# A change to a kernel

A Trainium2 kernel in raw Bass. Each change is traced through the code before it is run; then its result is given, and at the end why.

## The inputs

From the reference program:

~~~python
kernel_name = 'mk_conv_seq_d2_conv_nchw256_r2_c8f706'
~~~

The reference program's inputs, by name, type and shape:

~~~text
x: float32 [4, 128, 32, 32]
L0_conv_tm1_w: float32 [4, 128, 3, 3]
L0_conv_tm1_b: float32 [4]
L0_conv_tr1_w: float32 [2, 128, 3, 3]
L0_conv_tr1_b: float32 [2]
L0_conv_dcn1_w: float32 [128, 128, 3, 3]
L0_conv_bn1_g: float32 [128]
L0_conv_bn1_b: float32 [128]
L0_conv_tm2_w: float32 [4, 128, 3, 3]
L0_conv_tm2_b: float32 [4]
L0_conv_tr2_w: float32 [2, 128, 3, 3]
L0_conv_tr2_b: float32 [2]
L0_conv_dcn2_w: float32 [128, 128, 3, 3]
L0_conv_bn2_g: float32 [128]
L0_conv_bn2_b: float32 [128]
L1_conv_wq: float32 [16, 128]
L1_conv_bq: float32 [16]
L1_conv_wk: float32 [16, 128]
L1_conv_bk: float32 [16]
L1_conv_wv: float32 [128, 128]
L1_conv_bv: float32 [128]
L1_conv_gamma: float32 []
~~~

## The kernel

This version passes the check below. Parts that the changes do not touch are left out, as marked.

~~~python
import concourse.bass as bass
from concourse import mybir
from contextlib import ExitStack
def deform_resblock_attention(nc, x, tm_w, tm_b, tr_w, tr_b, dcn_w, bn_g, bn_b,
                              wq, bq, wk, bk, wv, bv, gamma, out, tables):
    f32, i32, bf16 = mybir.dt.float32, mybir.dt.int32, mybir.dt.bfloat16
    ALU, ACT, AX = mybir.AluOpType, mybir.ActivationFunctionType, mybir.AxisListType
    N, C, H, W = x.shape
    HW = H * W
    PIX = N * HW
    P = 128
    assert N * W == P and C == P
    KH = 3
    TAPS = KH * KH
    NOFF = 6
    BANK = 512
    TS = HW // P
    TROWS = P // W
    GTILES = BANK // P
    IGROUPS = TS // GTILES
    GROUPS = N * IGROUPS
    GT = TAPS * GTILES
    ITILES = IGROUPS * GT
    TILES = GROUPS * GT
    DENSE_FROM = TAPS // 2
    DENSE = [2] * GROUPS
    MOST = max(DENSE)
    GATHER = [[k for k in range(TAPS) if not DENSE_FROM <= k < DENSE_FROM + d] for d in DENSE]
    STEPS = [len(taps) for taps in GATHER]
    FIRST = [sum(STEPS[:g]) for g in range(GROUPS + 1)]
    BLOCKS = [(g, s) for g in range(GROUPS) for s in range(STEPS[g])]
    NB = len(BLOCKS)
# ... lines 33 to 38 stand in the diff
    ST_RING = 6
    SEL_RING = 3
    PARTS = 3
    HK = PARTS * W
    ROUND = 12582912.0
    REACH = P - W
    BN_EPS = 1e-5
    D = wq.shape[0]
    LAYERS = 2
    BV = LAYERS * NOFF
    GAM = BV + C
    ROWLEN = GAM + 1
# ... lines 51 to 54 left out
    with ExitStack() as ctx:
        def sb(name, shape, dt=f32):
            return ctx.enter_context(nc.sbuf_tensor(name, shape, dt))
        def sem(name):
            return ctx.enter_context(nc.semaphore(name))
        X = sb("X", [P, PIX])
        A = [sb(f"A{l}", [P, PIX]) for l in range(LAYERS)]
        XN = [X, A[1]]
        XT = sb("XT", [P, PIX // P, C])
        ZS = sb("ZS", [P, KH, TS, KH * NOFF])
        US = sb("US", [P, TS, KH, NOFF])
        OFT = sb("OFT", [P, N, TS, NOFF])
        band = sb("band", [P, KH, 2 * REACH + P])
        ident = band[:, 1, REACH:REACH + P]
        identb = sb("identb", [P, P], bf16)
        zeros = sb("zeros", [P, 4 * C])
        ones = sb("ones", [1, P])
        grid_i = sb("grid_i", [P, 2], i32)
        gridw = sb("gridw", [P, 1])
# ... lines 74 to 87 stand in the diff
        grid_w = sb("grid_w", [P, W])
        HP = sb("HP", [P, 2, MOST * GTILES, 2, PARTS, W], bf16)
        HS = sb("HS", [HK, 2, MOST, 2, BANK], bf16)
        SEL = sb("SEL", [P, QT + 1, P], bf16)
        ST = sb("ST", [P, ST_RING, BANK])
        CTD = sb("CTD", [P, BANK])
        V = sb("V", [P, V_RING, GTILES, C])
        U = sb("U", [P, V_RING, GTILES, C])
# ... lines 96 to 99 left out
        rowb = sb("rowb", [P, ROWLEN])
        bn = [sb(f"bn{l}", [P, 2]) for l in range(LAYERS)]
        stats = sb("stats", [P, GROUPS, 6])
        mv = sb("mv", [P, 2])
        nrm = sb("nrm", [P, 8])
# ... lines 105 to 114 stand in the diff
        qk_T = sb("qk_T", [P, 2, STACK])
        wv_T = sb("wv_T", [P, C])
        cols_row = sb("cols_row", [1, 6, STACK])
# ... lines 118 to 142 left out
        bank = [ctx.enter_context(nc.psum_tensor(f"bank{i}", [P, BANK], f32))[:] for i in range(2)]
        pair = [ctx.enter_context(nc.psum_tensor(f"pair{i}", [P, 2 * BANK], f32)) for i in range(3)]
# ... lines 145 to 150 left out
        conv_acc = pair[0][:, 0:BANK]
        dense_acc = pair[0][:, BANK:2 * BANK]
        hat_acc = pair[1][:, 0:BANK]
        job_acc = pair[1][:, BANK:2 * BANK]
# ... lines 155 to 160 stand in the diff
        small_in = sem("small_in")
        consts = sem("consts")
# ... lines 163 to 166 left out
        setup_cp = sem("setup_cp")
# ... lines 168 to 172 left out
        u_pe = sem("u_pe")
        u_act = sem("u_act")
        off_pe = sem("off_pe")
        off_ready = sem("off_ready")
        dve_step = sem("dve_step")
        rows_ready = sem("rows_ready")
        wgt_ready = sem("wgt_ready")
        table_out = [[sem(f"table_out{l}_{n}") for n in range(N)] for l in range(LAYERS)]
# ... lines 181 to 186 stand in the diff
        acc_cp = [sem(f"acc_cp{l}") for l in range(LAYERS)]
        acc_stats = [sem(f"acc_stats{l}") for l in range(LAYERS)]
        var_ready = sem("var_ready")
        root_ready = sem("root_ready")
        norm_ready = sem("norm_ready")
        xn_ready = sem("xn_ready")
# ... lines 193 to 215 left out
        hats_full = [sem(f"hats_full{l}") for l in range(LAYERS)]
        hats_rest = [sem(f"hats_rest{l}") for l in range(LAYERS)]
        hats_high = [sem(f"hats_high{l}") for l in range(LAYERS)]
        hats_mid = [sem(f"hats_mid{l}") for l in range(LAYERS)]
        hats_ready = [sem(f"hats_ready{l}") for l in range(LAYERS)]
        hats_turned = [sem(f"hats_turned{l}") for l in range(LAYERS)]
        hs_ready = [sem(f"hs_ready{l}") for l in range(LAYERS)]
        hx_mm = [sem(f"hx_mm{l}") for l in range(LAYERS)]
        hx_ready = [sem(f"hx_ready{l}") for l in range(LAYERS)]
        hy_mm = [sem(f"hy_mm{l}") for l in range(LAYERS)]
        st_ready = [sem(f"st_ready{l}") for l in range(LAYERS)]
# ... lines 227 to 233 stand in the diff
        MASKS = sum(p != "h" for p in Q_PARTS + K_PARTS) + (Q_PARTS + K_PARTS).count("l")
        def tile_cols(l, n, t):
            return XN[l][:, n * HW + t * P:n * HW + (t + 1) * P]
        AHEAD = 2
        TURN_AT = {n: 2 + 2 * (n - AHEAD) for n in range(AHEAD, N)}
        SUMS_AT = {n: TURN_AT[N - 1] + 2 + 3 * (n - AHEAD) for n in range(AHEAD, N)}
# ... lines 240 to 243 left out
        SUM_Y = {at + 2: n for n, at in SUMS_AT.items()}
        RELU = {at - 2: n for n, at in TURN_AT.items()}
        POSITIONS = max(SUM_Y) + 1
# ... lines 247 to 252 stand in the diff
        for g in range(GROUPS):
            assert sum(ROWS[g]) == QT * DENSE[g]
            for at, count in enumerate(ROWS[g]):
                done = sum(ROWS[g][:at])
                USED[FIRST[g] - (g > 0) + at] = [(g, y) for y in range(done, done + count)]
# ... lines 258 to 271 left out
        def casts_step(i):
            if i < 2:
                return 1, {0: "top", 1: "middle"}[i]
            g, s = BLOCKS[i]
# ... lines 276 to 281 stand in the diff
            return table(n).rearrange("r (e d c) -> (r e) d c", e=2, d=2)
        def turn_acc(n, half):
            return xt_acc[half] if n < AHEAD else job_acc
        def z_acc(n):
            return (hat_acc if n < AHEAD else job_acc)[:, 0:TS * TAPS * NOFF]
# ... lines 287 to 317 left out
        for half in range(2):
# ... lines 319 to 332 left out
        def keymax_pair(n, t):
            return pair[t % 2 if n == 0 else 0]
# ... lines 335 to 340 stand in the diff
                sp.dma_start(dcn_nat[m][:], dcn_w[m].rearrange("o c i j -> o (c i j)")).then_inc(dcnw_in[m], 16)
            def write_table(l, n):
                sp.wait_ge(xt_dve, l * N + n + 1)
                sp.wait_ge(xt_act, l * N + n + 1)
                for dy in range(2):
# ... lines 346 to 359 stand in the diff
            sp.dma_start(off_nat[1][0:4, :], tm_w[1].rearrange("o c i j -> o (c i j)")).then_inc(offw_in[1], 16)
            sp.dma_start(off_nat[1][4:6, :], tr_w[1].rearrange("o c i j -> o (c i j)")).then_inc(offw_in[1], 16)
            sp.dma_start(row[:, NOFF:NOFF + 4], tm_b[1].rearrange("(a n) -> a n", a=1)).then_inc(small_in, 16)
            sp.dma_start(row[:, NOFF + 4:NOFF + 6], tr_b[1].rearrange("(a n) -> a n", a=1)).then_inc(small_in, 16)
            for m in range(LAYERS):
                sp.dma_start(bn[m][:, 0:1], bn_g[m].rearrange("(n a) -> n a", a=1)).then_inc(small_in, 16)
                sp.dma_start(bn[m][:, 1:2], bn_b[m].rearrange("(n a) -> n a", a=1)).then_inc(small_in, 16)
            sp.dma_start(row[:, BV:BV + C], bv.rearrange("(a n) -> a n", a=1)).then_inc(small_in, 16)
            sp.dma_start(row[:, GAM:GAM + 1], gamma.rearrange("(a n) -> a n", a=1)).then_inc(small_in, 16)
            for j, b in enumerate((bq, bk)):
                sp.dma_start(cols_row[:, j, :].rearrange("a (b d) -> a b d", d=D),
                             b.rearrange("(a u d) -> a u d", a=1, u=1)
                             .broadcast_to([1, len(Q_PARTS), D])).then_inc(small_in, 16)
            for j, w in enumerate((wq, wk, wv)):
                sp.dma_start(qkv_nat[0:w.shape[0], j, :], w).then_inc(small_in, 16)
            for n in range(1, N):
                write_table(0, n)
            sp.wait_ge(turned[0], NB)
            for n in range(N):
                write_table(1, n)
            for n in range(N):
                for half in range(2):
                    sp.wait_ge(out_ready, n * 2 + half + 1)
                    sp.dma_start(out[n].rearrange("c h w -> c (h w)")[:, half * BANK:(half + 1) * BANK],
                                 OUT[:, half, :]).then_inc(out_dma[half], 16)
            for half in range(2):
                sp.wait_ge(out_dma[half], 16 * N)
        @block.gpsimd
        def _(pool):
            pool.memset(band[:], 0.0).then_inc(consts, 1)
            pool.wait_ge(consts, 1)
            for j in range(KH):
                pool.affine_select(out=band[:, j, :], in_=band[:, j, :], compare_op=ALU.not_equal, fill=1.0,
                                   base=REACH - (j - 1), pattern=[[-1, 2 * REACH + P]],
                                   channel_multiplier=1).then_inc(consts, 1)
            pool.wait_ge(consts, 1 + KH)
# ... lines 396 to 402 left out
            pool.iota(seli[:, QT, :].rearrange("p (y x) -> p y x", x=W), pattern=[[0, P // W], [1, W]], base=0,
                      channel_multiplier=0).then_inc(consts, 1)
            pool.wait_ge(consts, CONSTS)
            pool.tensor_copy(identb[:], ident).then_inc(identb_ready, 1)
            pool.wait_ge(identb_ready, 1)
            for l in range(LAYERS):
                pool.wait_ge(fill_out, 16 * FILLS)
                for i, (g, s) in enumerate(BLOCKS):
                    n = g // IGROUPS
                    if s == 0 and g % IGROUPS == 0:
                        pool.wait_ge(rows_ready, 3 * l + min(n, AHEAD) + 1)
# ... lines 414 to 416 left out
                    for r in range(GTILES):
                        if i >= UNITS:
                            pool.wait_ge(corner[l], GTILES * (i - UNITS) + r + 1)
# ... lines 420 to 425 left out
            pool.wait_ge(turned_cp[1], NB)
# ... lines 427 to 431 left out
        def _(act):
# ... lines 433 to 436 left out
            act.wait_ge(consts_dve, 2)
            act.sqrt(warm[:], ones[:, 0:1])
# ... lines 439 to 447 stand in the diff
                             z_acc(n).rearrange("p (t x j) -> p t x j", t=TS, x=KH)).then_inc(z_act, 1)
                def u_copy(n):
                    act.wait_ge(u_pe, l * N + n + 1)
                    act.copy(US[:].rearrange("p t y j -> p (t y j)"), u_acc).then_inc(u_act, 1)
                def xt_copy(n):
                    act.wait_ge(xt_pe, 2 * (l * N + n) + 2)
                    if l:
                        act.wait_ge(table_out[0][n], 16 * 2)
                    act.copy(XT[:, n * TS + 4:(n + 1) * TS, :], turn_acc(n, 1)[:]).then_inc(xt_act, 1)
                def setup(i):
                    act.wait_ge(setup_pe, i + 1)
                    if i == 0:
                        act.copy(off_T[0][:], setup_acc(i)[:, 0:TAPS * NOFF])
                        act.copy(rowb[:, 0:NOFF], setup_acc(i)[:, 128:128 + NOFF])
                    elif i < 7:
                        m, third = divmod(i - 1, 3)
                        k0, k1 = (0, 4, 8, 9)[third:third + 2]
                        act.copy(dcn_T[m][:, k0:k1, :].rearrange("p k o -> p (k o)"), setup_acc(i)[:, 0:(k1 - k0) * P])
                    else:
                        act.copy(off_T[1][:], setup_acc(i)[:, 0:TAPS * NOFF])
                        act.copy(rowb[:, NOFF:ROWLEN], setup_acc(i)[:, 128:128 + ROWLEN - NOFF])
                        act.copy(wv_T[:], setup_acc(i)[:, 384:512])
                        act.copy(cols[:], setup_acc(i)[0:STACK, 60:66])
                        for j in range(2):
                            at = 320 + j * 32
                            act.copy(qk_T[:, j, :].rearrange("p (b d) -> p b d", d=D),
                                     setup_acc(i)[:, at:at + D].unsqueeze(1).broadcast_to([P, len(Q_PARTS), D]))
                    act.drain().then_inc(setup_cp, 1)
                if l:
                    act.wait_ge(norm_ready, 1)
# ... lines 478 to 498 stand in the diff
                    for r in rows:
                        tile = block_tile(i) + r
                        act.wait_ge(gathered[i % UNITS][r], gathers(l, i))
                        act.activation(V[:, i % V_RING, r, :], G[:, i % UNITS, r, 0:C], ACT.Copy,
                                       scale=wgt[:, tile:tile + 1, 0])
                        act.activation(U[:, i % V_RING, r, :], G[:, i % UNITS, r, 3 * C:4 * C], ACT.Copy,
                                       scale=wgt[:, tile:tile + 1, 3]).then_inc(scaled[l], 1)
                def hats_top(g):
# ... lines 507 to 509 left out
                    tiles = DENSE[g] * GTILES
                    act.copy(HP[:, g % 2, 0:tiles, :, 0, :].rearrange("p t a w -> p (t a) w"),
                             hatf[:, 0:tiles].rearrange("p t a w -> p (t a) w")).then_inc(hats_high[l], 1)
                def hats_middle(g):
                    act.wait_ge(hats_rest[l], g + 1)
                    tiles = DENSE[g] * GTILES
                    act.copy(HP[:, g % 2, 0:tiles, :, 1, :].rearrange("p t a w -> p (t a) w"),
                             hatr[:, 0:tiles].rearrange("p t a w -> p (t a) w")).then_inc(hats_mid[l], 1)
# ... lines 518 to 521 left out
                def column_copy(g, j):
# ... lines 523 to 526 left out
                    act.copy(HX[:, d % 2, :], hat_acc).then_inc(hx_ready[l], 1)
                def dense_copy(g, j):
                    d = TAP0[g] + j
                    act.wait_ge(dense_mm[l], QT * (d + 1))
                    if d:
                        act.wait_ge(dense_conv[l], d)
# ... lines 533 to 538 stand in the diff
                hats_copy(0, 0)
                column_copy(0, 0)
                act.wait_ge(wgt_ready, l * N + 1)
                scale(0, range(GTILES))
# ... lines 543 to 546 left out
                for i, (g, s) in enumerate(BLOCKS):
                    act.wait_ge(turned[l], i + 1)
                    if i >= 2:
                        act.wait_ge(conv_mm[l], i - 1)
                    act.copy(CT[:, i % 2, :], turn_bank).then_inc(turned_cp[l], 1)
                    if i + 3 < NB:
                        if BLOCKS[i + 3][1] == 0 and BLOCKS[i + 3][0] % IGROUPS == 0:
                            act.wait_ge(wgt_ready, l * N + BLOCKS[i + 3][0] // IGROUPS + 1)
# ... lines 555 to 584 left out
            def relu(n):
                for half in range(2):
                    own = slice(n * HW + half * BANK, n * HW + (half + 1) * BANK)
                    act.wait_ge(res_add, 2 * n + half + 1)
                    act.activation(F[:, own], F[:, own], ACT.Relu, bias=bn_shift).then_inc(f_ready, 1)
            def misc_copy(job):
                what, n, half = job
                if what in "qk":
# ... lines 593 to 596 left out
                    act.activation(qk32[:, j, half * BANK:(half + 1) * BANK], job_bank(job)[0:STACK], ACT.Identity,
                                   bias=cols[:, j:j + 1]).then_inc(qk_cp, 1)
# ... lines 599 to 607 left out
            def normalise(n):
# ... lines 609 to 611 left out
                for t in range(YD, TS):
                    act.activation(yT[:, t, :], out_tile(t)[:, 0:C], ACT.Copy,
                                   scale=einv[:, n, t:t + 1]).then_inc(y_act, 1)
# ... lines 615 to 651 left out
        def _(dve):
            steps = [0]
            def step(instruction):
                steps[0] += 1
                instruction.then_inc(dve_step, 1)
                dve.wait_ge(dve_step, steps[0])
# ... lines 658 to 667 left out
            dve.wait_ge(consts, CONSTS)
            step(dve.tensor_scalar(grid_i[:, 0:1], grid_i[:, 0:1], W - 1, None, ALU.bitwise_and))
            step(dve.tensor_scalar(grid_i[:, 1:2], grid_i[:, 1:2], W.bit_length() - 1, None,
                                   ALU.logical_shift_right))
            dve.tensor_copy(gridw[:], grid_i[:, 0:1])
# ... lines 673 to 714 stand in the diff
                step(last)
                for e in range(2):
                    last = dve.tensor_scalar(hat[:, e], hat[:, e], 1.0, -1.0, ALU.min, ALU.add)
                step(last)
                for s, (dy, dx) in enumerate(CORNERS):
                    last = dve.tensor_tensor(wgt[:, tiles, s], hat[:, dy, 0], hat[:, dx, 1], ALU.mult)
                last.then_inc(wgt_ready, 1)
            for l in range(LAYERS):
                def xt_copy(n):
                    dve.wait_ge(xt_pe, 2 * (l * N + n) + 1)
# ... lines 725 to 747 stand in the diff
                dve.wait_ge(wgt_ready, l * N + 1)
                def corner_sums(i):
                    for r in range(GTILES):
                        tile = block_tile(i) + r
                        dve.wait_ge(gathered[i % UNITS][r], gathers(l, i))
                        dve.wait_ge(scaled[l], GTILES * i + r + 1)
                        for corner_no, to in ((1, V), (2, U)):
                            last = dve.scalar_tensor_tensor(
# ... lines 756 to 761 stand in the diff
                    hat2 = hatf[:, 0:tiles].rearrange("p t a w -> p (t a) w")
                    step(dve.tensor_tensor(
                        hatf[:, 0:tiles],
                        pos[:, :, at:at + tiles].rearrange("p a t -> p t a").unsqueeze(3)
# ... lines 766 to 768 left out
                    dve.tensor_scalar(hat2, hat2, 1.0, -1.0, ALU.min, ALU.add).then_inc(hats_full[l], 1)
                def hats_split(g):
                    tiles = DENSE[g] * GTILES
                    dve.wait_ge(hats_full[l], g + 1)
                    dve.wait_ge(hats_high[l], g + 1)
                    dve.tensor_tensor(hatr[:, 0:tiles].rearrange("p t a w -> p (t a) w"),
                                      hatf[:, 0:tiles].rearrange("p t a w -> p (t a) w"),
                                      HP[:, g % 2, 0:tiles, :, 0, :].rearrange("p t a w -> p (t a) w"),
                                      ALU.subtract).then_inc(hats_rest[l], 1)
                def hats_last(g):
                    tiles = DENSE[g] * GTILES
                    dve.wait_ge(hats_rest[l], g + 1)
                    dve.wait_ge(hats_mid[l], g + 1)
                    dve.tensor_tensor(HP[:, g % 2, 0:tiles, :, 2, :].rearrange("p t a w -> p (t a) w"),
                                      hatr[:, 0:tiles].rearrange("p t a w -> p (t a) w"),
                                      HP[:, g % 2, 0:tiles, :, 1, :].rearrange("p t a w -> p (t a) w"),
                                      ALU.subtract).then_inc(hats_ready[l], 1)
                def product(g, y):
# ... lines 787 to 792 left out
                    dve.tensor_tensor(ST[:, all_y % ST_RING, :], sel_acc[all_y % SEL_RING], HX[:, d % 2, :],
                                      ALU.mult).then_inc(st_ready[l], 1)
                def group_stats(g):
                    dve.wait_ge(acc_cp[l], g + 1)
                    dve.bn_stats(stats[:, g, :], A[l][:, g * BANK:(g + 1) * BANK]).then_inc(acc_stats[l], 1)
                hats_first(0)
                hats_split(0)
                hats_last(0)
                corner_sums(0)
# ... lines 802 to 807 stand in the diff
                    for now in USED.get(i + 1, ()):
                        product(*now)
                    if more:
                        if BLOCKS[i + 2][1] == 0 and BLOCKS[i + 2][0] % IGROUPS == 0:
                            dve.wait_ge(wgt_ready, l * N + BLOCKS[i + 2][0] // IGROUPS + 1)
# ... lines 813 to 818 stand in the diff
                    if what == "split":
                        hats_split(made)
                    if what == "last":
                        hats_last(made)
# ... lines 823 to 850 stand in the diff
                for half in range(2):
                    own = slice(n * HW + half * BANK, n * HW + (half + 1) * BANK)
                    dve.scalar_tensor_tensor(F[:, own], F[:, own], bn_scale, X[:, own], ALU.mult,
                                             ALU.add).then_inc(res_add, 1)
            def take_high(n, j):
                dve.wait_ge(part_cast, 4 * n + j + 1)
                dve.scalar_tensor_tensor(resid[:, j, :], parts[:, j, :], cols[:, 2 + j:3 + j], qk32[:, j, :],
                                         ALU.mult, ALU.add).then_inc(resid_ready, 1)
            def take_middle(n, j):
                dve.wait_ge(part_cast, 4 * n + 2 + j + 1)
                dve.scalar_tensor_tensor(stacks[0:STACK, n, j, :], parts[:, j, :], cols[:, 4 + j:5 + j],
                                         resid[:, j, :], ALU.mult, ALU.add).then_inc(stack_ready, 1)
# ... lines 863 to 866 left out
            def split_max(n):
# ... lines 868 to 872 left out
                dve.tensor_tensor(nmax_p[:, b, 2, :], nmax_r[:, b, :], nmax_p[:, b, 1, :],
                                  ALU.subtract).then_inc(max_split, 1)
            def normalise(n):
# ... lines 876 to 878 left out
                for t in range(0, TS, 3):
                    tiles = min(3, TS - t)
                    sums = out_acc[t // 3][:, 0:tiles * (C + 1)].rearrange("p (t c) -> p t c", c=C + 1)[:, :, C]
                    dve.reciprocal(einv[:, n, t:t + tiles], sums).then_inc(einv_ready, 1)
                dve.wait_ge(einv_ready, 3 * (n + 1))
                for t in range(YD):
                    dve.tensor_scalar(yT[:, t, :], out_tile(t)[:, 0:C], einv[:, n, t:t + 1], None,
                                      ALU.mult).then_inc(y_ready, 1)
# ... lines 887 to 935 left out
        def _(pe):
            def transposes(bank_cols, tiles):
                for j, tile in enumerate(tiles):
                    last = pe.transpose(bank_cols[:, j * P:(j + 1) * P], tile, ident)
                return last
            def warm_up(count, to=bank[0]):
                for _ in range(count):
# ... lines 943 to 949 stand in the diff
                        if half:
                            pe.wait_ge(xt_dve, l * N + n + 1)
                        elif n > AHEAD:
                            pe.wait_ge(xt_act, l * N + n)
                    elif l * N + n:
                        pe.wait_ge((xt_dve, xt_act)[half], l * N + n)
# ... lines 956 to 966 stand in the diff
                        if l * N + n:
                            pe.wait_ge(z_act, l * N + n)
                        if n == AHEAD:
                            pe.wait_ge(xt_act, l * N + N)
                        elif n > AHEAD:
                            pe.wait_ge(off_ready, l * N + n)
                        elif l and n == 0:
                            pe.wait_ge(hx_ready[0], NT)
                    for t in range(4 * half, 4 * half + 4):
                        last = pe.matmul(z_acc(n)[:, t * TAPS * NOFF:(t + 1) * TAPS * NOFF], tile_cols(l, n, t),
                                         off_T[l][:], start=True, stop=True)
                    if half:
                        last.then_inc(z_pe, 1)
                def sum_x(n):
                    pe.wait_ge(z_act, l * N + n + 1)
                    if l * N + n:
                        pe.wait_ge(off_ready, l * N + n)
                    for j in range(KH):
                        last = pe.matmul(u_acc, band[:, j, REACH:REACH + P], ZS[:, j, :, :].rearrange("p t j -> p (t j)"),
                                         start=(j == 0), stop=(j == KH - 1))
# ... lines 987 to 993 stand in the diff
                                         band[:, 1, REACH + by:REACH + by + P], US[:, t0 + other:t1 + other, dy + 1, :],
                                         start=(j == 0), stop=(j == len(moves) - 1))
                    last.then_inc(off_pe, 1)
                def setup(i):
                    if i:
                        pe.wait_ge(setup_cp, i)
                    if i == 4:
                        pe.wait_ge(off_ready, N)
                    if i in (0, SETUPS - 1):
                        m = min(i, 1)
                        pe.wait_ge(offw_in[m], 16 * 2)
                        w = off_nat[m][:].rearrange("o (c y x) -> o x y c", x=KH, y=KH)
                        for k in range(TAPS):
                            pe.transpose(setup_acc(i)[:, k * NOFF:(k + 1) * NOFF], w[:, k // KH, k % KH, :],
                                         ident[0:NOFF, 0:NOFF])
                    if i == 0:
                        pe.wait_ge(bias_in, 16 * 2)
                        pe.wait_ge(consts_dve, 2)
                        last = pe.matmul(setup_acc(i)[:, 128:128 + NOFF], ones[:], row[:, 0:NOFF], start=True, stop=True)
                    elif i < SETUPS - 1:
                        m, third = divmod(i - 1, 3)
                        pe.wait_ge(dcnw_in[m], 16)
                        w = dcn_nat[m][:].rearrange("o (c k) -> o k c", k=TAPS)
                        last = transposes(setup_acc(i), [w[:, k, :] for k in range(*(0, 4, 8, 9)[third:third + 2])])
                    else:
                        pe.wait_ge(small_in, 16 * SMALL)
                        pe.wait_ge(consts_dve, 2 + MASKS)
                        for j in range(6):
                            pe.matmul(setup_acc(i)[0:STACK, 60 + j:61 + j], cols_row[:, j, :], ones[:, 0:1],
                                      start=True, stop=True)
                        pe.matmul(setup_acc(i)[:, 128:128 + ROWLEN - NOFF], ones[:], row[:, NOFF:ROWLEN],
                                  start=True, stop=True)
                        pe.transpose(setup_acc(i)[:, 320:320 + D], qkv_nat[0:D, 0, :], ident[0:D, 0:D])
                        pe.transpose(setup_acc(i)[:, 352:352 + D], qkv_nat[0:D, 1, :], ident[0:D, 0:D])
# ... lines 1028 to 1068 stand in the diff
                        pe.wait_ge(hats_ready[l], g + 1)
                    if TAP0[g] + j:
                        pe.wait_ge(hx_ready[l], TAP0[g] + j)
                    else:
                        pe.wait_ge(z_act, l * N + AHEAD)
                    to = hat_acc.bitcast(bf16)[0:HK, :].rearrange("q (a t p) -> q a t p", a=2, t=GTILES)
# ... lines 1075 to 1164 left out
            def misc_job(job):
                what, n, half = job
                to = job_bank(job)
# ... lines 1168 to 1284 left out
~~~

## The check

Each version is built for the chip and then run in the instruction-level simulator with its race detector on. The run must end, and the outputs must be finite and agree with the reference within bounds. A version can fail by a data race, a semaphore race, a deadlock, NaN or inf, wrong values, a read of memory that it has not written, or a refusal by the build. The simulator fills memory that was never written with NaN and refuses most reads of bytes that still belong to an earlier tile. The race detector takes semaphore waits and drains, with what follows from them, as order. Queue order serves between TensorE's matmuls and transposes, except in the row-tile case below; on another engine it does not order a compute instruction's write after an earlier compute instruction's read, whatever the distance. It also counts as data races, when nothing orders them, two engines on one PSUM bank and 32-partition quadrant, reads included; two matmuls from different row tiles of one tiling mode into one bank and quadrant; and two Pool instructions in which different Q7 cores both read or both write the same 16 partitions, the cores being counted from each operand's start partition. A wait on an engine's compute instruction covers its earlier compute instructions. Most reads of SBUF or PSUM bytes last written under another tensor's name are refused, padding included.

## Change 1, to the kernel above

~~~diff
--- before.py
+++ after.py
@@ -33,6 +33,7 @@
     TAP0 = [sum(DENSE[:g]) for g in range(GROUPS + 1)]
     NT = TAP0[GROUPS]
     QT = TS
+    ADD_STEPS = (1, 3, 5)
     CORNERS = [(0, 0), (1, 0), (0, 1), (1, 1)]
     UNITS = 4
     V_RING = 4
@@ -74,14 +75,15 @@
         gridr = sb("gridr", [P, 1])
         tile_i = sb("tile_i", [P, TS], i32)
         gridh = sb("gridh", [P, TS])
-        base = sb("base", [P, 2, N * TS])
-        rowpos = sb("rowpos", [P, 2, KH, N * TS])
+        grid_off = sb("grid_off", [P, TS, NOFF])
+        start = [sb(f"start{l}", [P, TS, NOFF]) for l in range(LAYERS)]
+        part_off = sb("part_off", [P, TS, NOFF])
         pos = sb("pos", [P, 2, TILES])
         low = sb("low", [P, 2, TILES])
         dist = sb("dist", [P, 2, 2, ITILES])
         hat = sb("hat", [P, 2, 2, ITILES])
         wgt = sb("wgt", [P, TILES, 4])
-        rowf = sb("rowf", [P, TILES])
+        lowx = sb("lowx", [P, TILES])
         rowi = sb("rowi", [P, TILES], i32)
         G = sb("G", [P, UNITS, GTILES, 4 * C])
         grid_wi = sb("grid_wi", [P, W], i32)
@@ -105,10 +107,9 @@
         veps = nrm[:, 0:1]
         root = nrm[:, 1:2]
         rinv = nrm[:, 2:3]
-        sq = nrm[:, 3:4]
         corr = nrm[:, 4:5]
+        negmean = nrm[:, 6:7]
         bn_scale = nrm[:, 5:6]
-        mscale = nrm[:, 6:7]
         bn_shift = nrm[:, 7:8]
         warm = sb("warm", [1, 1])
         qkv_nat = sb("qkv_nat", [P, 3, C])
@@ -155,6 +156,7 @@
         u_acc = job_acc[:, 0:TS * KH * NOFF]
         off_acc = job_acc[:, TS * KH * NOFF:TS * (KH + 1) * NOFF]
         x_in = [sem(f"x_in{n}") for n in range(N)]
+        x_half = sem("x_half")
         offw_in = [sem(f"offw_in{l}") for l in range(LAYERS)]
         bias_in = sem("bias_in")
         dcnw_in = [sem(f"dcnw_in{m}") for m in range(LAYERS)]
@@ -181,6 +183,7 @@
         gathered = [[sem(f"gathered{u}_{r}") for r in range(GTILES)] for u in range(UNITS)]
         scaled = [sem(f"scaled{l}") for l in range(LAYERS)]
         corner = [sem(f"corner{l}") for l in range(LAYERS)]
+        halves_added = [sem(f"halves_added{l}") for l in range(LAYERS)]
         turned = [sem(f"turned{l}") for l in range(LAYERS)]
         turned_cp = [sem(f"turned_cp{l}") for l in range(LAYERS)]
         conv_mm = [sem(f"conv_mm{l}") for l in range(LAYERS)]
@@ -227,7 +230,8 @@
         dense_mm = [sem(f"dense_mm{l}") for l in range(LAYERS)]
         dense_cp = [sem(f"dense_cp{l}") for l in range(LAYERS)]
         dense_conv = [sem(f"dense_conv{l}") for l in range(LAYERS)]
-        CONSTS = 1 + KH + 7
+        BAND = 1 + KH + 2
+        CONSTS = BAND + 5
         SMALL = 2 * LAYERS + 9
         TABLE_AT = [0] + [(n - 1) * HW for n in range(1, N)]
         FILLS = 2 * 2
@@ -247,6 +251,7 @@
         WEIGHTS = {6: 1, POSITIONS + 1: 2, POSITIONS + 3: 3}
         LATE_SETUP = {POSITIONS + 1 + i: 4 + i for i in range(4)}
         SETUPS = 8
+        GRID_AT = max(LATE_SETUP) + 4
         assert POSITIONS < FIRST[3] and max(WEIGHTS) + 3 < FIRST[4]
         ROWS = [[2, 3, 3, 3, 3, 2] if g == 0 else [2, 2, 2, 2, 3, 3, 2] for g in range(GROUPS)]
         USED = {}
@@ -276,6 +281,8 @@
             if g + 2 >= GROUPS:
                 return None, None
             return g + 2, {3: "top", 5: "middle"}.get(s)
+        def added(i):
+            return sum(s in ADD_STEPS for g, s in BLOCKS[:i])
         def table(n):
             return tables[min(n, 1)][0:((N - 1 if n else 1) * HW + W) // 2, :]
         def pixels(n):
@@ -335,6 +342,10 @@
         block = ctx.enter_context(nc.Block())
         @block.sync
         def _(sp):
+            def load_first():
+                for half, done in enumerate((x_in[0], x_half)):
+                    sp.dma_start(X[:, half * BANK:(half + 1) * BANK],
+                                 x[0].rearrange("c h w -> c (h w)")[:, half * BANK:(half + 1) * BANK]).then_inc(done, 16)
             def load_image(n):
                 sp.dma_start(X[:, n * HW:(n + 1) * HW], x[n].rearrange("c h w -> c (h w)")).then_inc(x_in[n], 16)
             def load_dcn(m):
@@ -346,14 +357,14 @@
                     first = TABLE_AT[n] + W - dy * W
                     sp.dma_start(pixels(n)[first:first + HW, dy, :].rearrange("(t p) c -> p t c", p=P),
                                  XT[:, n * TS:(n + 1) * TS, :]).then_inc(table_out[l][n], 16)
-            load_image(0)
+            load_first()
             sp.wait_ge(consts_dve, 1)
             for n in (0, 1):
                 sp.dma_start(pixels(n)[0:W, 0, :], zeros[0:W, 0:C]).then_inc(fill_out, 16)
                 sp.dma_start(pixels(n)[(N - 1 if n else 1) * HW:, 1, :], zeros[0:W, 0:C]).then_inc(fill_out, 16)
+            write_table(0, 0)
+            load_image(1)
             load_dcn(0)
-            load_image(1)
-            write_table(0, 0)
             load_image(2)
             load_image(3)
             load_dcn(1)
@@ -439,9 +450,11 @@
             for l in range(LAYERS):
                 def relu_input(n):
                     if l:
-                        own = slice(n * HW, (n + 1) * HW)
-                        act.activation(XN[1][:, own], A[0][:, own], ACT.Relu, bias=bn_shift,
-                                       scale=bn_scale).then_inc(xn_ready, 1)
+                        parts_of = 1 if n else 2
+                        for part in range(parts_of):
+                            own = slice(n * HW + part * BANK, n * HW + (part + 1) * HW // parts_of)
+                            act.activation(XN[1][:, own], A[0][:, own], ACT.Relu, bias=bn_shift,
+                                           scale=bn_scale).then_inc(xn_ready, 1)
                 def z_copy(n):
                     act.wait_ge(z_pe, l * N + n + 1)
                     act.copy(ZS[:].rearrange("p x t j -> p t x j"),
@@ -478,21 +491,18 @@
                     act.wait_ge(acc_cp[0], GROUPS)
                 relu_input(0)
                 if l == 0:
-                    xt_copy(0)
                     setup(0)
-                    z_copy(0)
-                    u_copy(0)
-                    for i in range(1, 4):
-                        setup(i)
-                else:
-                    xt_copy(0)
-                    z_copy(0)
-                    u_copy(0)
+                xt_copy(0)
+                z_copy(0)
+                u_copy(0)
                 for n in range(1, AHEAD):
                     relu_input(n)
                     xt_copy(n)
                     z_copy(n)
                     u_copy(n)
+                if l == 0:
+                    for i in range(1, 4):
+                        setup(i)
                 def scale(i, rows):
                     if rows[0] == 0 and i >= V_RING:
                         act.wait_ge(turned[l], i - V_RING + 1)
@@ -533,6 +543,8 @@
                     act.copy(CTD[:], dense_acc).then_inc(dense_cp[l], 1)
                 def group_copy(g):
                     act.wait_ge(conv_mm[l], FIRST[g + 1])
+                    if g + 1 == GROUPS:
+                        act.wait_ge(acc_stats[l], GROUPS)
                     act.copy(A[l][:, g * BANK:(g + 1) * BANK], conv_acc).then_inc(acc_cp[l], 1)
                 hats_top(0)
                 hats_middle(0)
@@ -673,42 +685,44 @@
             dve.tensor_copy(gridr[:], grid_i[:, 1:2])
             dve.tensor_copy(grid_w[:], grid_wi[:])
             step(dve.tensor_copy(gridh[:], tile_i[:]))
+            dve.memset(grid_off[:], 0.0)
             step(dve.tensor_scalar(gridh[:], gridh[:], gridr[:], None, ALU.add))
+            dve.tensor_scalar(grid_w[:], grid_w[:], -0.5, None, ALU.add)
+            dve.tensor_scalar(grid_off[:, :, 4], gridh[:], -0.5, None, ALU.add)
+            step(dve.tensor_scalar(grid_off[:, :, 5], grid_off[:, :, 5], gridw[:], -0.5, ALU.add, ALU.add))
+            def bias_and_grid(l):
+                return dve.tensor_tensor(start[l][:], grid_off[:], rowb[:, l * NOFF:(l + 1) * NOFF].unsqueeze(1)
+                                         .broadcast_to([P, TS, NOFF]), ALU.add)
             def tile_range(n0, n1):
                 return slice(n0 * ITILES, n1 * ITILES)
             def positions(n0, n1):
                 tiles = tile_range(n0, n1)
-                off = OFT[:, n0:n1, :, :].rearrange("p n t j -> p j (n t)")
-                cur = slice(n0 * TS, n1 * TS)
-                dve.tensor_tensor(base[:, 0, cur].rearrange("p (n t) -> p n t", t=TS), OFT[:, n0:n1, :, 4],
-                                  gridh[:].unsqueeze(1).broadcast_to([P, n1 - n0, TS]), ALU.add)
-                step(dve.tensor_scalar(base[:, 1, cur], off[:, 5], gridw[:], None, ALU.add))
-                dve.tensor_tensor(rowpos[:, :, 0, cur], base[:, :, cur], off[:, 0:4:2], ALU.subtract)
-                dve.tensor_copy(rowpos[:, :, 1, cur], base[:, :, cur])
-                step(dve.tensor_tensor(rowpos[:, :, 2, cur], base[:, :, cur], off[:, 0:4:2], ALU.add))
+                off = OFT[:, n0:n1, :, :].rearrange("p n t j -> p j (n t)").rearrange("p j (g i) -> p j g i", i=GTILES)
+                dst = pos[:, :, tiles].rearrange("p a (g e d i) -> p a d e g i", e=KH, d=KH, i=GTILES)
+                dve.tensor_tensor(dst[:, :, 1, 0], off[:, 4:6], off[:, 0:4:2], ALU.subtract)
+                dve.tensor_copy(dst[:, :, 1, 1], off[:, 4:6])
+                step(dve.tensor_tensor(dst[:, :, 1, 2], off[:, 4:6], off[:, 0:4:2], ALU.add))
                 for a in range(2):
-                    src = rowpos[:, a, :, cur].rearrange("p e (g i) -> p e g i", i=GTILES)
-                    cross = off[:, 2 * a + 1].rearrange("p (g i) -> p g i", i=GTILES).unsqueeze(1) \
-                        .broadcast_to([P, KH, (n1 - n0) * IGROUPS, GTILES])
-                    dst = pos[:, a, tiles].rearrange("p (g e d i) -> p d e g i", e=KH, d=KH, i=GTILES)
-                    dve.tensor_tensor(dst[:, 0], src, cross, ALU.subtract)
-                    dve.tensor_copy(dst[:, 1], src)
-                    last = dve.tensor_tensor(dst[:, 2], src, cross, ALU.add)
+                    cross = off[:, 2 * a + 1].unsqueeze(1).broadcast_to([P, KH, (n1 - n0) * IGROUPS, GTILES])
+                    dve.tensor_tensor(dst[:, a, 0], dst[:, a, 1], cross, ALU.subtract)
+                    last = dve.tensor_tensor(dst[:, a, 2], dst[:, a, 1], cross, ALU.add)
                 step(last)
             def sample_rows(n0, n1):
                 tiles = tile_range(n0, n1)
-                step(dve.tensor_scalar(low[:, :, tiles], pos[:, :, tiles], -0.5, 0.0, ALU.add, ALU.max))
-                step(dve.tensor_scalar(low[:, :, tiles], low[:, :, tiles], float(H - 2), ROUND, ALU.min, ALU.add))
-                step(dve.tensor_scalar(low[:, :, tiles], low[:, :, tiles], -ROUND, None, ALU.add))
-                step(dve.scalar_tensor_tensor(rowf[:, tiles], low[:, 0, tiles], float(W), low[:, 1, tiles],
-                                              ALU.mult, ALU.add))
+                step(dve.tensor_scalar(low[:, :, tiles], pos[:, :, tiles], ROUND, ROUND, ALU.add, ALU.max))
+                dve.tensor_scalar(low[:, 0, tiles], low[:, 0, tiles], ROUND + H - 2, -ROUND, ALU.min, ALU.add)
                 for n in range(n0, n1):
                     own = tile_range(n, n + 1)
-                    last = dve.tensor_scalar(rowi[:, own], rowf[:, own], float(TABLE_AT[n] + W), None, ALU.add)
-                last.then_inc(rows_ready, 1)
+                    last = dve.tensor_scalar(lowx[:, own], low[:, 1, own], ROUND + W - 2,
+                                             float(TABLE_AT[n] + W) - ROUND, ALU.min, ALU.add)
+                step(last)
+                dve.scalar_tensor_tensor(rowi[:, tiles], low[:, 0, tiles], float(W), lowx[:, tiles],
+                                         ALU.mult, ALU.add).then_inc(rows_ready, 1)
+                step(dve.tensor_scalar(low[:, 1, tiles], low[:, 1, tiles], ROUND + W - 2, -ROUND, ALU.min, ALU.add))
             def bilinear_weights(n):
                 tiles = tile_range(n, n + 1)
-                step(dve.tensor_tensor(dist[:, 0], pos[:, :, tiles], low[:, :, tiles], ALU.subtract))
+                step(dve.scalar_tensor_tensor(dist[:, 0], pos[:, :, tiles], 0.5, low[:, :, tiles], ALU.add,
+                                              ALU.subtract))
                 step(dve.tensor_scalar(dist[:, 1], dist[:, 0], -1.0, None, ALU.add))
                 for e in range(2):
                     last = dve.scalar_tensor_tensor(hat[:, e], dist[:, e], -1.0, dist[:, e], ALU.mult, ALU.max)
@@ -725,23 +739,26 @@
                     if l:
                         dve.wait_ge(table_out[0][n], 16 * 2)
                     dve.tensor_copy(XT[:, n * TS:n * TS + 4, :], turn_acc(n, 0)[:]).then_inc(xt_dve, 1)
-                def add_bias(n):
+                def offsets(n):
+                    dve.wait_ge(u_act, l * N + n + 1)
+                    step(dve.tensor_tensor(part_off[:], US[:, :, 1, :], start[l][:], ALU.add))
                     dve.wait_ge(off_pe, l * N + n + 1)
-                    dve.tensor_tensor(OFT[:, n, :, :], off_acc.rearrange("p (t j) -> p t j", j=NOFF),
-                                      rowb[:, l * NOFF:(l + 1) * NOFF].unsqueeze(1).broadcast_to([P, TS, NOFF]),
+                    dve.tensor_tensor(OFT[:, n, :, :], off_acc.rearrange("p (t j) -> p t j", j=NOFF), part_off[:],
                                       ALU.add).then_inc(off_ready, 1)
+                dve.wait_ge(setup_cp, SETUPS if l else 1)
+                if l == 0:
+                    step(bias_and_grid(0))
                 xt_copy(0)
                 if l == 0:
                     dve.tensor_scalar(SEL[:], seli[:], gridw[:], None, ALU.is_equal).then_inc(sel_ready, 1)
-                dve.wait_ge(setup_cp, SETUPS if l else 1)
-                add_bias(0)
+                offsets(0)
                 dve.wait_ge(off_ready, l * N + 1)
                 positions(0, 1)
                 sample_rows(0, 1)
                 bilinear_weights(0)
                 for n in range(1, AHEAD):
                     xt_copy(n)
-                    add_bias(n)
+                    offsets(n)
                 dve.wait_ge(off_ready, l * N + AHEAD)
                 positions(1, AHEAD)
                 sample_rows(1, AHEAD)
@@ -756,6 +773,11 @@
                                 to[:, i % V_RING, r, :], G[:, i % UNITS, r, corner_no * C:(corner_no + 1) * C],
                                 wgt[:, tile:tile + 1, corner_no], to[:, i % V_RING, r, :], ALU.mult, ALU.add)
                         last.then_inc(corner[l], 1)
+                def add_halves(i):
+                    if BLOCKS[i][1] in ADD_STEPS:
+                        dve.wait_ge(corner[l], GTILES * (i + 1))
+                        dve.tensor_tensor(V[:, i % V_RING], V[:, i % V_RING], U[:, i % V_RING], ALU.add) \
+                            .then_inc(halves_added[l], 1)
                 def hats_first(g):
                     tiles = DENSE[g] * GTILES
                     at = g * GT + DENSE_FROM * GTILES
@@ -802,6 +824,7 @@
                 for now in USED[0]:
                     product(*now)
                 corner_sums(1)
+                add_halves(1)
                 hats_first(1)
                 for i, (g, s) in enumerate(BLOCKS):
                     more = i + 2 < NB
@@ -813,6 +836,8 @@
                         corner_sums(i + 2)
                     if s == 1 and g:
                         group_stats(g - 1)
+                    if more:
+                        add_halves(i + 2)
                     made, what = hats_step(i)
                     if what == "first":
                         hats_first(made)
@@ -823,28 +848,31 @@
                     if i in TURN_FIRST:
                         xt_copy(TURN_FIRST[i])
                     if i in SUM_Y:
-                        add_bias(SUM_Y[i])
+                        offsets(SUM_Y[i])
                     if i == POSITIONS:
                         dve.wait_ge(off_ready, (l + 1) * N)
                         positions(AHEAD, N)
                         sample_rows(AHEAD, N)
                     if i in WEIGHTS:
                         bilinear_weights(WEIGHTS[i])
-                group_stats(GROUPS - 1)
+                    if l == 0 and i == GRID_AT:
+                        dve.wait_ge(setup_cp, SETUPS)
+                        step(bias_and_grid(1))
+                dve.wait_ge(conv_mm[l], NB)
+                dve.bn_stats(stats[:, GROUPS - 1, :], conv_acc).then_inc(acc_stats[l], 1)
                 dve.wait_ge(acc_stats[l], GROUPS)
                 step(dve.bn_aggr(mv[:], stats[:].rearrange("p g s -> p (g s)")))
                 dve.tensor_scalar(veps, mv[:, 1:2], BN_EPS, None, ALU.add).then_inc(var_ready, 1)
+                step(dve.tensor_scalar(negmean, mv[:, 0:1], -1.0, None, ALU.mult))
                 dve.wait_ge(small_in, 16 * SMALL)
                 dve.wait_ge(root_ready, l + 1)
                 dve.wait_ge(var_ready, l + 1)
                 step(dve.reciprocal(rinv, root))
-                step(dve.tensor_tensor(sq, rinv, rinv, ALU.mult))
-                step(dve.tensor_tensor(corr, sq, veps, ALU.mult))
+                step(dve.scalar_tensor_tensor(corr, rinv, veps, rinv, ALU.mult, ALU.mult))
                 step(dve.tensor_scalar(corr, corr, -0.5, 1.5, ALU.mult, ALU.add))
-                step(dve.tensor_tensor(rinv, rinv, corr, ALU.mult))
-                step(dve.tensor_tensor(bn_scale, rinv, bn[l][:, 0:1], ALU.mult))
-                step(dve.tensor_tensor(mscale, mv[:, 0:1], bn_scale, ALU.mult))
-                dve.tensor_tensor(bn_shift, bn[l][:, 1:2], mscale, ALU.subtract).then_inc(norm_ready, 1)
+                step(dve.scalar_tensor_tensor(bn_scale, corr, rinv, bn[l][:, 0:1], ALU.mult, ALU.mult))
+                dve.scalar_tensor_tensor(bn_shift, bn_scale, negmean, bn[l][:, 1:2], ALU.mult,
+                                         ALU.add).then_inc(norm_ready, 1)
             dve.wait_ge(norm_ready, LAYERS)
             dve.wait_ge(acc_cp[1], GROUPS)
             def add_residual(n):
@@ -943,7 +971,7 @@
                     pe.matmul(to, zeros[:, 0:P], zeros[:], start=True, stop=True)
             pe.wait_ge(consts_dve, 1)
             warm_up(3)
-            pe.wait_ge(consts, CONSTS)
+            pe.wait_ge(consts, BAND)
             for l in range(LAYERS):
                 def turn_input(n, half):
                     if n >= AHEAD:
@@ -956,11 +984,11 @@
                     if l and n == 0:
                         pe.wait_ge(st_ready[0], QT * NT)
                     transposes(turn_acc(n, half), [tile_cols(l, n, 4 * half + j) for j in range(4)]).then_inc(xt_pe, 1)
-                def image_in(n):
+                def image_in(n, half=1):
                     if l == 0:
-                        pe.wait_ge(x_in[n], 16)
+                        pe.wait_ge(x_half if n == 0 and half else x_in[n], 16)
                     else:
-                        pe.wait_ge(xn_ready, n + 1)
+                        pe.wait_ge(xn_ready, n + 2 if n else half + 1)
                 def products(n, half):
                     if half == 0:
                         image_in(n)
@@ -987,7 +1015,7 @@
                     last.then_inc(u_pe, 1)
                 def sum_y(n):
                     pe.wait_ge(u_act, l * N + n + 1)
-                    moves = [(0, 0, 0), (-1, -W, 0), (1, W, 0), (-1, P - W, -1), (1, W - P, 1)]
+                    moves = [(-1, -W, 0), (1, W, 0), (-1, P - W, -1), (1, W - P, 1)]
                     for j, (dy, by, other) in enumerate(moves):
                         t0, t1 = max(0, -other), TS - max(0, other)
                         last = pe.matmul(off_acc.rearrange("p (t j) -> p t j", j=NOFF)[:, t0:t1, :],
@@ -1028,41 +1056,34 @@
                         last = pe.transpose(setup_acc(i)[:, 384:512], qkv_nat[:, 2, :], ident)
                     last.then_inc(setup_pe, 1)
                 if l == 0:
-                    image_in(0)
-                    turn_input(0, 0)
-                    turn_input(0, 1)
                     setup(0)
-                    pe.wait_ge(setup_cp, 1)
-                    products(0, 0)
-                    products(0, 1)
-                    sum_x(0)
-                    sum_y(0)
-                    for i in range(1, 4):
-                        setup(i)
-                else:
-                    image_in(0)
-                    turn_input(0, 0)
-                    turn_input(0, 1)
-                    products(0, 0)
-                    products(0, 1)
-                    sum_x(0)
-                    sum_y(0)
-                for n in range(1, AHEAD):
-                    image_in(n)
-                    turn_input(n, 0)
-                    turn_input(n, 1)
+                for n in range(AHEAD):
+                    for half in range(2):
+                        image_in(n, half)
+                        turn_input(n, half)
+                    if l == 0 and n == 0:
+                        pe.wait_ge(setup_cp, 1)
                     products(n, 0)
                     products(n, 1)
                     sum_x(n)
                     sum_y(n)
+                if l == 0:
+                    for i in range(1, 4):
+                        setup(i)
                 def turn(i):
-                    pe.wait_ge(corner[l], GTILES * (i + 1))
+                    by_dve = BLOCKS[i][1] in ADD_STEPS
+                    if by_dve:
+                        pe.wait_ge(halves_added[l], added(i + 1))
+                    else:
+                        pe.wait_ge(corner[l], GTILES * (i + 1))
                     if i:
                         pe.wait_ge(turned_cp[l], i)
                     for r in range(GTILES):
                         to = turn_bank[:, r * P:(r + 1) * P]
-                        pe.matmul(to, V[:, i % V_RING, r, :], ident, start=True, stop=False, is_transpose=True)
-                        last = pe.matmul(to, U[:, i % V_RING, r, :], ident, start=False, stop=True, is_transpose=True)
+                        last = pe.matmul(to, V[:, i % V_RING, r, :], ident, start=True, stop=by_dve, is_transpose=True)
+                        if not by_dve:
+                            last = pe.matmul(to, U[:, i % V_RING, r, :], ident, start=False, stop=True,
+                                             is_transpose=True)
                     last.then_inc(turned[l], 1)
                 def turn_hats(g, j):
                     if j == 0:
~~~

### Trace

1. The hunks in order:
- `ADD_STEPS`: block steps 1, 3 and 5.
- `base`, `rowpos` and `rowf` go; `grid_off`, `start`, `part_off` and `lowx` come. `sq` and `mscale` go; `negmean` takes nrm column 6.
- Semaphores `x_half` and `halves_added[l]`.
- `BAND`, `GRID_AT`, `added(i)`.
- SP: image 0 in two halves; `write_table(0, 0)` before `load_image(1)`.
- ACT: `relu_input(0)` in two parts, setups reordered, last `group_copy` waits on `acc_stats`.
- DVE: grid folded into `start`, positions shifted by -0.5, new `sample_rows`, `offsets`, `add_halves`, last statistics read from PSUM, shorter normalisation.
- PE: waits `BAND`, setups reordered, centre move dropped from `sum_y`, `turn` with one or two matmuls.

2. Sizes. Per partition 256 + 768 bytes leave. `grid_off`, two `start` and `part_off` add 4 × 192 = 768, and `lowx` replaces `rowf`. Space does not grow. Three semaphores are added; the full count is not printed.

3. `BAND` = 1+3+2 = 6 and `CONSTS` = 11, equal to the former 1+3+7. The memset and three selects of `band` give 4. Pool instructions 5 and 6 are left out. PE reads the band at 6, which covers the printed writers. DVE still waits for `CONSTS`.

4. Grid setup. Does `grid_off` get read before its memset lands? The memset precedes the stepped `gridh` add, and that step's wait covers it. Column 4 gets gridh-0.5. Column 5 is zero + gridw - 0.5, and its step also covers the `grid_w` shift. `start[0]` also reads rowb 0:6, after `dve.wait_ge(setup_cp, SETUPS if l else 1)`, whose increment comes from ACT's drain. Every byte has a writer.

5. Image 0. Tiles 0–3 are columns 0:512, signalled on `x_in[0]`; tiles 4–7 signal `x_half`. `image_in(0, 0)` and `image_in(0, 1)` wait on each in turn. In layer 1, `relu_input(0)` writes 0:512 then 512:1024 and gives xn_ready 1, 2. Image 1 gives 3, image 3 gives 5, matching `n + 2`. The residual's read of X follows through PE and the tables' copies.

6. SP order. `write_table(0, 0)` needs xt_dve and xt_act at 1. DVE's copy now needs setup_cp 1, so PE setup(0), which needs offw_in[0] and bias_in. The printed SP stream holds neither load, so they come from another queue. Neither depends on `load_image(1)` or `load_dcn(0)`. PE goes setup(0), turns, products, sums; ACT goes setup(0), xt, z, u. These agree.

7. Setups 1–3 run after image 1 on both engines. PE's setup(1) follows `sum_y(1)`; ACT's follows `u_copy(1)`. Could PE reuse the bank, or read dcn_T[0], before ACT has copied? PE next waits on `hats_ready`, whose chain needs `hats_mid` from ACT's `hats_middle(0)`, issued after setup(3). Convolution reads follow `turned_cp`, later still. `setup_acc`'s bank is left out. Nothing printed shows a collision.

8. `offsets(n)`. US[:, :, 1, :] is the term of the dropped (0, 0, 0) move, so the sum is kept. The first remaining move, (-1, -W, 0), has t0=0, t1=8 and start=True, so it covers every output. Its band slice is 64:192; the widest is 192:320 of 320. Can ACT overwrite US during DVE's read? `u_copy(n)` waits for `sum_x(n)`, which waits off_ready ≥ l*N+n; that increment follows the stepped read. This also holds at l=1, n=0, at 4. `part_off` is rewritten at n=1 after off_ready 1, at n=2 after off_ready 2, and at n=3 after a u_act that depends on off_ready 3. The write after read is ordered by waits, not by queue.

9. `positions`. `dst` is p a d e g i. The first three writes fill d=1 for e=0,1,2 with base minus, equal, plus offsets 0 and 2. A step follows, then the cross offsets 1 and 3 fill d=0 and d=2. Formulas match the old ones. Each operand has at most three free dimensions, as the three 3-D patterns need.

10. `sample_rows`. pos' + ROUND rounds to an integer and is clamped at 0. `low[:, 0]` becomes min(·, 30), for H=32 as TS=8 and the four images give. `lowx` is clamped x plus TABLE_AT+32, integers below 2^24 throughout. `step(last)` completes both before `rowi = 32*low0 + lowx`. Rewriting `low[:, 1]` after its read by `lowx` is covered by that step. `rows_ready` rises once per call, three per layer, as Pool's `3 * l` expects. The weight distance restores 0.5: (pos'+0.5)-low. `grid_w` carries the same -0.5 for the dense hats.

11. `add_halves`. Block 1: corner ≥ 8, then slot 1 of V gets V+U, halves_added 1. Block 3 gives 2 and block 5 gives 3; block 8 (group 1, step 1) gives 4, and added(9)=4. The last such block is 54, giving 24. PE then transposes V alone with start and stop. ACT reuses slot i only after turned ≥ i+1, behind the DVE write and read.
Can it lock? At i = 7g+1 `group_stats(g - 1)` precedes the addition for step 3. It needs acc_cp g, hence conv_mm 7g and ACT's `group_copy`. Blocks to step 2 are already released. ACT's position for that copy is left out; a copy placed behind the turn of step 3 would close a cycle, and no printed line does that.

12. Late grid. POSITIONS = 12, LATE_SETUP is 13..16, GRID_AT = 20. DVE waits setup_cp 8 with corners to block 22 issued, so PE and ACT can reach iteration 16. `small_in` loads precede SP's later table writes. `start[1]` is written under a step, before layer 1.

13. Last statistics. DVE waits conv_mm ≥ 56, reads `conv_acc` and raises acc_stats to 8. ACT's last copy waits both. Could the two engines read one bank and quadrant together? `act.wait_ge(acc_stats[l], GROUPS)` separates them. The Trainium skill's PSUM page makes even two reads a collision, so this line is the needed one; DVE takes a single PSUM input, which is legal. DVE awaits no ACT result before that increment, so there is no cycle. Layer 1's `dve.wait_ge(acc_cp[1], GROUPS)` protects A[1].

14. Normalisation. corr = 1.5-0.5·rinv²·veps; scale = corr·rinv·gamma; shift = beta-scale·mean. Each dependent value is stepped, and `negmean` shares no column with ACT's `root`. The result is the old one.

15. The riskiest new access is the PSUM read by `bn_stats`, closed by ACT's acc_stats wait. The residual doubt is ACT's unseen group-copy position and the unseen setup banks. No printed line yields a fault, so a pass is forecast.

Verdict before the run: it passes the check (chance of passing: 82 in 100).

### Result

The version passed the check. It also gave the right result on a Trainium2 chip.

## Why change 1 passed

A near version failed with a data race:

~~~text
PsumBankConflict: PSUM bank conflict (core 0): Activation READ(pair1) and the earlier DVE READ(pair1) both use PSUM bank 5, partitions 0-31, and nothing orders them: the earlier instruction is DVE instruction #26 and engine Activation is only synchronized with DVE instructions through #2.
Prior Instruction I-4885 : DVE TensorTensor wait:S[u_pe]>=1 out=[dt.float32@part_off_set:[[48, 128], [1, 48]]] in=[dt.float32@pair1_set+518:[[1024, 128], [18, 8], [1, 6]], dt.float32@start0_set:[[48, 128], [1, 48]]] op=AluOpType.add  update:S[dve_step]++1
[cut]
~~~

From that version to this one:

~~~diff
--- before.py
+++ after.py
@@ -462,6 +462,5 @@
                 def u_copy(n):
                     act.wait_ge(u_pe, l * N + n + 1)
-                    act.copy(US[:, :, 0::2, :], u_acc.rearrange("p (t y j) -> p t y j", y=KH, j=NOFF)[:, :, 0::2, :]) \
-                        .then_inc(u_act, 1)
+                    act.copy(US[:].rearrange("p t y j -> p (t y j)"), u_acc).then_inc(u_act, 1)
                 def xt_copy(n):
                     act.wait_ge(xt_pe, 2 * (l * N + n) + 2)
@@ -545,4 +544,6 @@
                 def group_copy(g):
                     act.wait_ge(conv_mm[l], FIRST[g + 1])
+                    if g + 1 == GROUPS:
+                        act.wait_ge(acc_stats[l], GROUPS)
                     act.copy(A[l][:, g * BANK:(g + 1) * BANK], conv_acc).then_inc(acc_cp[l], 1)
                 hats_top(0)
@@ -740,7 +741,6 @@
                     dve.tensor_copy(XT[:, n * TS:n * TS + 4, :], turn_acc(n, 0)[:]).then_inc(xt_dve, 1)
                 def offsets(n):
-                    dve.wait_ge(u_pe, l * N + n + 1)
-                    step(dve.tensor_tensor(part_off[:], u_acc.rearrange("p (t y j) -> p t y j", y=KH, j=NOFF)[:, :, 1],
-                                           start[l][:], ALU.add))
+                    dve.wait_ge(u_act, l * N + n + 1)
+                    step(dve.tensor_tensor(part_off[:], US[:, :, 1, :], start[l][:], ALU.add))
                     dve.wait_ge(off_pe, l * N + n + 1)
                     dve.tensor_tensor(OFT[:, n, :, :], off_acc.rearrange("p (t j) -> p t j", j=NOFF), part_off[:],
@@ -989,5 +989,5 @@
                         pe.wait_ge(x_half if n == 0 and half else x_in[n], 16)
                     else:
-                        pe.wait_ge(xn_ready, n + half + 1)
+                        pe.wait_ge(xn_ready, n + 2 if n else half + 1)
                 def products(n, half):
                     if half == 0:
~~~

The easiest place to break is the new `offsets(n)`, which takes the middle U term, dropped from `sum_y`, in parallel with PE's remaining matmuls. That term is produced in `u_acc`, inside `job_acc`, the second bank of pair1. ACT must read the same bank in `u_copy`.

The near version let both engines start on `u_pe`. DVE read `u_acc` directly (`pair1_set+518` = 512 + 6, the y = 1 term) with `wait:S[u_pe]>=1`. The message says that nothing orders this against an ACT read of bank 5, partitions 0-31. ACT's instruction is cut; it is likely the `u_copy` of image 0. The check's text and the Trainium skill's PSUM page both count two engines on one bank and quadrant as a conflict, reads included.

Here ACT copies the whole of `u_acc`, and DVE runs `dve.wait_ge(u_act, l * N + n + 1)` before reading `US[:, :, 1, :]`. DVE's source is now SBUF, written before `u_act` rises. Its later read of `off_acc`, in the same bank, waits on `off_pe`; PE's `sum_y` itself waits on `u_act`, so ACT has finished with the bank. The next `sum_x` waits on `off_ready`, which protects US and puts that `sum_x`'s writes to the bank after DVE's read of `off_acc`.

The trace in hindsight. Step 8 decided most of it: it kept the centre term and ordered the reuse of US and `part_off`. It did not weigh the PSUM bank that ACT and DVE would share if DVE read `u_acc`, the place where the near version failed; step 15 named `bn_stats` as the riskiest access instead.

Step 13 is false in "DVE awaits no ACT result before that increment": `group_stats` waits on `acc_cp[l]` up to 7 and `corner_sums` waits on `scaled[l]`. What holds is that none of these needs ACT's last `group_copy`.

Steps 3, 7 and 11 rested partly on left-out lines: Pool instructions 5 and 6, the setup banks, and the place of ACT's `group_copy`. The pass settles these for the simulator's check, and the chip gave the right result.

To carry over. When a change lets a second engine consume a PSUM result that another engine already copies out, check that a wait separates their accesses to that bank and quadrant, even if both only read; waiting on the common PE producer does not separate them.
